# A change to a kernel

A Trainium2 kernel in raw Bass. Each change is traced through the code before it is run; then its result is given, and at the end why.

## The inputs

From the reference program:

~~~python
kernel_name = 'mk_decoder_postln_d2_seqx_r8_daa6f8'
~~~

The reference program's inputs, by name, type and shape:

~~~text
x: float32 [64, 64, 128]
ctx_1024: float32 [64, 64, 128]
mask_BxS2_bk0: bool [64, 64]
L0_attn_Wq: float32 [128, 128]
L0_attn_bq: float32 [128]
L0_attn_Wk: float32 [128, 128]
L0_attn_bk: float32 [128]
L0_attn_Wv: float32 [128, 128]
L0_attn_bv: float32 [128]
L0_attn_Wo: float32 [128, 128]
L0_attn_bo: float32 [128]
L0_attn_rel_bias: float32 [16, 257]
L0_xattn_Wq: float32 [128, 128]
L0_xattn_Wk: float32 [128, 128]
L0_xattn_Wv: float32 [128, 128]
L0_xattn_Wo: float32 [128, 128]
L0_ffn_Ws1: float32 [128, 64]
L0_ffn_Ws2: float32 [64, 128]
L0_ffn_W1: float32 [8, 128, 64]
L0_ffn_W2: float32 [8, 64, 128]
L0_ffn_Wr: float32 [128, 8]
L1_attn_proj_mat: float32 [8, 128]
L1_attn_Wq: float32 [128, 128]
L1_attn_bq: float32 [128]
L1_attn_Wk: float32 [128, 128]
L1_attn_bk: float32 [128]
L1_attn_Wv: float32 [128, 128]
L1_attn_bv: float32 [128]
L1_attn_Wo: float32 [128, 128]
L1_attn_bo: float32 [128]
L1_xattn_g1: float32 [128]
L1_xattn_b1: float32 [128]
L1_xattn_g2: float32 [128]
L1_xattn_b2: float32 [128]
L1_xattn_Wq: float32 [128, 1024]
L1_xattn_Wkv: float32 [128, 2048]
L1_xattn_Wout: float32 [1024, 128]
L1_ffn_norm1_w: float32 [128]
L1_ffn_w1: float32 [512, 128]
L1_ffn_act_scale: float32 [1]
L1_ffn_act_bias: float32 [1]
L1_ffn_norm2_w: float32 [512]
L1_ffn_w2: float32 [128, 512]
~~~

## The kernel

This version passes the check below. Parts that the changes do not touch are left out, as marked.

~~~python
from contextlib import ExitStack
import numpy as np
import concourse.bass as bass
from concourse import mybir
F32 = mybir.dt.float32
BF16 = mybir.dt.bfloat16
I32 = mybir.dt.int32
ALU = mybir.AluOpType
ACT = mybir.ActivationFunctionType
AX = mybir.AxisListType
P = 128
S = 64
B = 64
H = 16
DH = 8
NT = B * S // P
T = 4
# ... lines 18 to 22 left out
CONST = {"ident": P, "headmask": H, "cos": S, "sin": S}
# ... lines 24 to 37 left out
class Count:
    def __init__(self, i, per):
        self.i, self.per = i, per
    def __call__(self, n):
        assert 1 <= n <= self.per
        return self.i * self.per + n
# ... lines 44 to 53 left out
def residual_step(nc, c, norm, step, tile, t, branch, x):
    step(nc.vector.tensor_tensor(norm.sums[:, t, :], branch, x, ALU.add))
# ... lines 56 to 58 left out
def residual_group(nc, c, norm, step, i, branch, x):
    step(nc.vector.tensor_tensor(norm.sums[:, :, :], branch, x, ALU.add))
    for t in range(T):
        last = nc.vector.bn_stats(norm.stats[:, t, :], norm.sums[:, t, :])
# ... lines 63 to 65 left out
        last = nc.vector.bn_aggr(norm.moments[:, t, :], norm.stats[:, t, :])
# ... lines 67 to 70 left out
def attention_phase(nc, ctx, c, name, cross):
    sb = lambda n, shape, dt=F32: ctx.enter_context(nc.sbuf_tensor(f"{name}_{n}", shape, dt))
# ... lines 73 to 75 left out
    stream, moments, rstd, ps = c["stream"], c["moments"], c["rstd"], c["psum"]
    pre = "c_" if cross else "a_"
    scale = float(DH) ** -0.5
# ... lines 79 to 95 left out
    names = ("staged xT_ps xT_sb proj_ps proj_sb v_ps v_sb kx scores softening shifted exped pT_ps pT_sb pv_ps inverse "
# ... lines 97 to 99 left out
    with nc.Block() as block:
# ... lines 101 to 108 left out
        def _(pe):
            def columns_of(g):
                pe.wait_ge(s["staged"], Count(g, 1)(1))
                for t in range(T):
                    last = nc.tensor.transpose(ps[:, 0, t * P:(t + 1) * P], xs[:, t, :], k("ident"))
                last.then_inc(s["xT_ps"], 1)
# ... lines 115 to 119 left out
            def project_in(g):
                pe.wait_ge(s["xT_sb"], Count(g, 1)(1))
# ... lines 122 to 129 left out
            def values(g):
# ... lines 131 to 136 left out
                last.then_inc(s["v_ps"], 1)
            def scores(g, t):
# ... lines 139 to 142 left out
                elif t == 1:
                    pe.wait_ge(s["v_sb"], Count(g, 1)(1))
# ... lines 145 to 208 left out
        def _(act):
            def columns_of(g):
                act.wait_ge(s["xT_ps"], Count(g, 1)(1))
                nc.scalar.copy(xT[:, :], ps[:, 0, :]).then_inc(s["xT_sb"], 1)
# ... lines 213 to 215 left out
            def project_in(g):
                if not cross:
                    act.wait_ge(s["proj_ps"], Count(g, 1)(1))
                    nc.scalar.activation(KT[:, :], ps[:, 0, :], ACT.Identity, bias=w("a_bk")).then_inc(s["proj_sb"], 1)
                    nc.scalar.activation(QT[:, :], ps[:, 1, :], ACT.Identity, bias=c["bq_scaled"][:, :],
                                         scale=scale).then_inc(s["proj_sb"], 1)
            def exponent(g, t):
                act.wait_ge(s["shifted"], Count(g, T)(t + 1))
                nc.scalar.activation(prob[:, t % 2, :, :], prob[:, t % 2, :, :], ACT.Exp,
                                     scale=scale if cross else 1.0).then_inc(s["exped"], 1)
# ... lines 226 to 253 left out
        def _(dve):
            def stage(g):
                for t in range(T):
                    tile = g * T + t
                    last = nc.vector.tensor_scalar(xs[:, t, :], stream[:, bass.ds(tile, 1), :],
                                                   moments[:, bass.ds(tile, 1), 0], rstd[:, bass.ds(tile, 1)],
                                                   ALU.subtract, ALU.mult)
                last.then_inc(s["staged"], 1)
                dve.wait_ge(s["staged"], Count(g, 1)(1))
                if cross:
                    nc.vector.tensor_scalar(stream[:, bass.ds(g * T, T), :], xs[:, :, :], 1.0, None, ALU.mult)
                else:
                    nc.vector.tensor_tensor(stream[:, bass.ds(g * T, T), :], xs[:, :, :],
                                            w("a_bo").unsqueeze(1).to_broadcast([P, T, P]), ALU.add)
            def rope(g):
                dve.wait_ge(s["proj_ps"], Count(g, 1)(1))
                for n, tab in enumerate(("cos", "sin", "cos", "sin")):
# ... lines 271 to 274 left out
            def values(g):
                dve.wait_ge(s["v_ps"], Count(g, 1)(1))
                for q in range(2):
                    for par in range(2):
# ... lines 279 to 282 left out
                        else:
                            bv = w("a_bv")[par * S:(par + 1) * S, :].rearrange("p (j e d) -> p j e d", e=2, d=DH)[:, :, par, :]
                            last = nc.vector.tensor_tensor(dst, src, bv.unsqueeze(1).to_broadcast([S, 4, PAIRS, DH]), ALU.add)
                last.then_inc(s["v_sb"], 1)
            def soften(g, t):
# ... lines 288 to 292 left out
                if not cross:
                    step(nc.vector.tensor_tensor(prob[:, t % 2, :, :], sc, c["relbias"][:, :, :], ALU.add))
                    sc = prob[:, t % 2, :, :]
                step(nc.vector.tensor_reduce(top[:, t % 2, :], sc, AX.X, ALU.max))
                nc.vector.tensor_tensor(prob[:, t % 2, :, :], sc, top[:, t % 2, :].unsqueeze(2).to_broadcast([P, H, S]),
                                        ALU.subtract).then_inc(s["shifted"], 1)
# ... lines 299 to 339 left out
        def _(pool):
            def keys(g, t):
                if t == 0:
                    if cross:
                        pool.wait_ge(s["roped"], Count(g, 1)(1))
                        nc.gpsimd.tensor_tensor(KT[:, :], ropes[:, 2, :], ropes[:, 3, :], ALU.add).then_inc(s["proj_sb"], 1)
                        nc.gpsimd.tensor_tensor(QT[:, :], ropes[:, 0, :], ropes[:, 1, :], ALU.add).then_inc(s["proj_sb"], 1)
# ... lines 347 to 364 left out
def stage_tiles(nc, c, xs, i):
    for t in range(T):
        tile = i * T + t
        last = nc.vector.tensor_scalar(xs[:, t, :], c["stream"][:, bass.ds(tile, 1), :], c["moments"][:, bass.ds(tile, 1), 0],
                                       c["rstd"][:, bass.ds(tile, 1)], ALU.subtract, ALU.mult)
    return last
def experts_phase(nc, ctx, c, name):
    sb = lambda n, shape, dt=F32: ctx.enter_context(nc.sbuf_tensor(f"{name}_{n}", shape, dt))
    s = {n: c["sem"](f"{name}_{n}") for n in (
        "staged xT_ps xT_sb logits_ps pad_zero gap expgap prob up pick relu_done gated hidden down_ps down_sb y_ps "
        "steps tile_done turn_done").split()}
    w, ps = c["w"], c["psum"]
# ... lines 377 to 384 left out
    with nc.Block() as block:
        @block.tensor
        def _(pe):
            pe.wait_ge(s["pad_zero"], 1)
            with pe.Fori(0, G) as i:
                one, up, down = Count(i, 1), Count(i, C + 1), Count(i, C)
                pe.wait_ge(s["staged"], one(1))
                for t in range(T):
                    last = nc.tensor.transpose(ps[:, 0, t * P:(t + 1) * P], xs[:, t, :], c["const"]("ident"))
                last.then_inc(s["xT_ps"], 1)
                pe.wait_ge(s["xT_sb"], one(1))
# ... lines 396 to 414 left out
                raise_(1)
                pick(0)
                pick(1)
                for n in range(C + 1):
                    if n + 2 < C + 1:
                        raise_(n + 2)
                    if n + 2 < C:
                        pick(n + 2)
                    pe.wait_ge(s["hidden"], up(n + 1))
                    last = nc.tensor.matmul(ps[:, 6, :], w("e_w2")[:, n * P:(n + 1) * P], hid[:, n, :],
                                            start=(n == 0), stop=(n == C))
                last.then_inc(s["down_ps"], 1)
                pe.wait_ge(s["down_sb"], one(1))
                for t in range(T):
                    last = nc.tensor.transpose(ps[:, 7, t * P:(t + 1) * P], yT[:, t * P:(t + 1) * P], c["const"]("ident"))
                last.then_inc(s["y_ps"], 1)
                pe.wait_ge(s["turn_done"], one(1))
        @block.scalar
        def _(act):
            with act.Fori(0, G) as i:
                one, up, down = Count(i, 1), Count(i, C + 1), Count(i, C)
                act.wait_ge(s["xT_ps"], one(1))
                nc.scalar.copy(xT[:, :], ps[:, 0, :]).then_inc(s["xT_sb"], 1)
                act.wait_ge(s["gap"], one(1))
                nc.scalar.activation(gap[:, :], gap[:, :], ACT.Exp).then_inc(s["expgap"], 1)
                def relu_of(n):
                    rows = P if n < C else F
                    act.wait_ge(s["up"], up(n + 1))
                    if 2 <= n < C:
                        act.wait_ge(s["gated"], down(n - 1))
                    nc.scalar.activation(relu[0:rows, n % 2, :], ps[0:rows, 2 + n % 2, :], ACT.Relu).then_inc(s["relu_done"], 1)
                relu_of(0)
                for n in range(C + 1):
                    if n + 1 <= C:
                        if n + 1 == C:
                            act.wait_ge(s["gated"], down(C - 1))
                        relu_of(n + 1)
                    if n < C:
                        act.wait_ge(s["gated"], down(n + 1))
                        nc.scalar.activation(hid[:, n, :], gated[:, n % 2, :], ACT.Square).then_inc(s["hidden"], 1)
                    else:
                        act.wait_ge(s["relu_done"], up(C + 1))
                        nc.scalar.activation(hid[0:F, n, :], relu[0:F, n % 2, :], ACT.Square).then_inc(s["hidden"], 1)
                act.wait_ge(s["down_ps"], one(1))
                nc.scalar.copy(yT[:, :], ps[:, 6, :]).then_inc(s["down_sb"], 1)
                act.wait_ge(s["turn_done"], one(1))
        @block.vector
        def _(dve):
            nc.vector.memset(hid[:, C, :], 0.0).then_inc(s["pad_zero"], 1)
            with dve.Fori(0, G) as i:
                one, up, down = Count(i, 1), Count(i, C + 1), Count(i, C)
                step = Chain(dve, s["steps"], i, STEPS)
                stage_tiles(nc, c, xs, i).then_inc(s["staged"], 1)
                dve.wait_ge(s["logits_ps"], one(1))
                nc.vector.tensor_scalar(logits[:, :, :], ps[:, 1, 0:T * E].rearrange("p (t e) -> p t e", e=E), 1.0, None, ALU.mult)
                for t in range(T):
                    last = nc.vector.max(best[:, t, :], ps[:, 1, t * E:(t + 1) * E])
                step(last)
                nc.vector.tensor_tensor(gap[:, :], best[:, :, 1], best[:, :, 0], ALU.subtract).then_inc(s["gap"], 1)
                step(nc.vector.tensor_tensor(chosen[:, :, :], logits[:, :, :], best[:, :, 0:1].to_broadcast([P, T, E]), ALU.is_equal))
                dve.wait_ge(s["expgap"], one(1))
                step(nc.vector.tensor_scalar(gap[:, :], gap[:, :], 1.0, None, ALU.add))
                step(nc.vector.reciprocal(gap[:, :], gap[:, :]))
                step(nc.vector.tensor_scalar(gap[:, :], gap[:, :], 1.0, None, ALU.is_ge))
                nc.vector.tensor_tensor(prob[:, :, :, :], chosen[:, :, :].unsqueeze(3).to_broadcast([P, T, E, F]),
                                        gap[:, :].unsqueeze(2).unsqueeze(3).to_broadcast([P, T, E, F]), ALU.mult).then_inc(s["prob"], 1)
                for n in range(C):
                    dve.wait_ge(s["relu_done"], up(n + 1))
                    dve.wait_ge(s["pick"], down(n + 1))
                    if n >= 2:
                        dve.wait_ge(s["hidden"], up(n - 1))
                    nc.vector.tensor_tensor(gated[:, n % 2, :], ps[:, 4 + n % 2, :], relu[:, n % 2, :], ALU.mult).then_inc(s["gated"], 1)
                for t in range(T):
                    if t == 0:
                        dve.wait_ge(s["y_ps"], one(1))
                    residual_step(nc, c, norm, step, i * T + t, t, ps[:, 7, t * P:(t + 1) * P], xs[:, t, :]).then_inc(s["tile_done"], 1)
                dve.wait_ge(s["tile_done"], Count(i, T)(T))
                assert step.n == STEPS, step.n
                keep_moments(nc, c, norm, i).then_inc(s["turn_done"], 1)
                dve.wait_ge(s["turn_done"], one(1))
# ... lines 495 to 501 stand in the diff
    Q4 = H // 4
    UNIT = 1024
    KU = H * M // UNIT
    UPG = T * KU + Q4 * 2
    MAGIC = 1.5 * 2.0 ** 23
    TWO_PI, HALF_PI = 6.2831850, 1.5707962
    xs, xT, norm = sb("xs", [P, T, P]), sb("xT", [P, T * P]), Norm(sb)
# ... lines 509 to 514 stand in the diff
    kvs = sb("kvs", [P, Q4, 2, M])
    kvm = sb("kvm", [P, T, Q4, 2, P])
    oT, yT = sb("oT", [P, Q4, T * P]), sb("yT", [P, T * P])
    half_pi, qb, vb = sb("half_pi", [P, 1]), sb("qb", [P, 1]), sb("vb", [P, P])
    kb = sb("kb", [P, 1])
    turn_scale = float(DH) ** -0.5 / (2 * np.pi)
    with nc.Block() as block:
        @block.tensor
        def _(pe):
            def columns_of(g):
                pe.wait_ge(s["staged"], Count(g, 1)(1))
                for t in range(T):
                    last = nc.tensor.transpose(ps[:, 6, t * P:(t + 1) * P], xs[:, t, :], c["const"]("ident"))
                last.then_inc(s["xT_ps"], 1)
            def keys_and_values(g):
                pe.wait_ge(s["xT_sb"], Count(g, 1)(1))
                nc.tensor.matmul(ps[:, 7, :], w("f_wk"), xT[:, :], start=True, stop=True).then_inc(s["k_ps"], 1)
                for t in range(T):
                    last = nc.tensor.matmul(ps[:, 6, t * P:(t + 1) * P], xT[:, t * P:(t + 1) * P], w("f_wv"), start=True, stop=True)
                last.then_inc(s["v_ps"], 1)
            def queries(g):
                pe.wait_ge(s["k_sb"], Count(g, 1)(1))
                nc.tensor.matmul(ps[:, 7, :], w("f_wq"), xT[:, :], start=True, stop=True).then_inc(s["q_ps"], 1)
            def angles(g, n):
                unit = Count(g, UPG)
                if n == 0:
                    pe.wait_ge(s["k_sb"], Count(g, 1)(1))
                if n == T * KU:
                    pe.wait_ge(s["q_sb"], Count(g, 1)(1))
                if n >= 2:
                    pe.wait_ge(s["reduced"], unit(n - 1))
                for q in range(2):
                    out = ps[:, 2 * (n % 2) + q, :]
                    if n < T * KU:
                        t, u = divmod(n, KU)
                        h = u * 8 + q * 4
                        last = nc.tensor.matmul(out, kT[:, t * P:(t + 1) * P], projX[:, h:h + 4, :], start=True, stop=True)
                    else:
                        last = nc.tensor.matmul(out, projX[:, 2 * (n - T * KU) + q, :], qT[:, :], start=True, stop=True)
                last.then_inc(s["z_ps"], 1)
            def key_values(g, t):
                if t >= 1:
                    pe.wait_ge(s["kv_sb"], Count(g, T)(t))
                for u in range(KU):
                    pe.wait_ge(s["feats"], Count(g, UPG)(t * KU + u + 1))
                    if t == 0 and u == 0:
                        pe.wait_ge(s["v_sb"], Count(g, 1)(1))
                    for h in range(8 * u, 8 * u + 8):
                        q, r = divmod(h, 4)
                        last = nc.tensor.matmul(ps[32 * r:32 * r + 32, 4 + q // 2, (q % 2) * 256:(q % 2 + 1) * 256],
                                                vS[:, t, h, :], feats[:, (t * KU + u) % 2, h % 8, :, :], start=True, stop=True)
                last.then_inc(s["kv_ps"], 1)
            def turn_key_values(g, t):
                pe.wait_ge(s["kv_sb"], Count(g, T)(t + 1))
                if t >= 1:
                    pe.wait_ge(s["kvT_sb"], Count(g, T)(t))
                for q in range(Q4):
                    for e in range(2):
                        n = 2 * q + e
                        last = nc.tensor.transpose(ps[:, 6 + n // 4, (n % 4) * P:(n % 4 + 1) * P], kvs[:, q, e, :], c["const"]("ident"))
                last.then_inc(s["kvT_ps"], 1)
            def outputs(g, q):
                pe.wait_ge(s["feats"], Count(g, UPG)(T * KU + 2 * q + 2))
                if q == 0:
                    pe.wait_ge(s["kvT_sb"], Count(g, T)(T))
                if q >= 2:
                    pe.wait_ge(s["o_sb"], Count(g, Q4)(q - 1))
                for t in range(T):
                    for e in range(2):
                        for r in range(4):
                            last = nc.tensor.matmul(ps[32 * r:32 * r + 32, 4 + q % 2, t * P:(t + 1) * P],
                                                    kvm[:, t, q, e, 32 * r:32 * r + 32], qf[:, q % 2, r, e, t * P:(t + 1) * P],
                                                    start=(e == 0), stop=(e == 1))
                last.then_inc(s["o_ps"], 1)
            def combine(g):
                for par in range(2):
                    for q in range(Q4):
                        if par == 0:
                            pe.wait_ge(s["o_sb"], Count(g, Q4)(q + 1))
                        at = (par * Q4 + q) * P
                        toks = oT[:, q, :].rearrange("p (t b s) -> p t b s", b=2, s=S)[:, :, par, :]
                        last = nc.tensor.matmul(ps[:, 6, par * 256:(par + 1) * 256], w("f_wo")[:, at:at + P], toks,
                                                start=(q == 0), stop=(q == Q4 - 1))
                last.then_inc(s["y_ps"], 1)
                pe.wait_ge(s["yT_sb"], Count(g, 1)(1))
                for t in range(T):
                    last = nc.tensor.transpose(ps[:, 7, t * P:(t + 1) * P], yT[:, t * P:(t + 1) * P], c["const"]("ident"))
                last.then_inc(s["yt_ps"], 1)
            def main(g, ahead):
                for t in range(T):
                    angles(g, 2 * t + 2)
                    key_values(g, t)
                    angles(g, 2 * t + 3)
                    if t >= 1:
                        turn_key_values(g, t - 1)
                turn_key_values(g, T - 1)
                for q in range(Q4):
                    for n in (T * KU + 2 * q + 2, T * KU + 2 * q + 3):
                        if n < UPG:
                            angles(g, n)
                        elif ahead:
                            pe.wait_ge(s["reduced"], Count(g, UPG)(n - 1))
                            angles(g + 1, n - UPG)
                    if ahead and q == 0:
                        pe.wait_ge(s["kvT_sb"], Count(g, T)(T))
                        columns_of(g + 1)
                    if ahead and q == 1:
                        keys_and_values(g + 1)
                    if ahead and q == 2:
                        queries(g + 1)
                    outputs(g, q)
                if ahead:
                    pe.wait_ge(s["v_sb"], Count(g + 1, 1)(1))
                    pe.wait_ge(s["q_sb"], Count(g + 1, 1)(1))
                combine(g)
                if ahead:
                    pe.wait_ge(s["out_read"], Count(g, 1)(1))
            pe.wait_ge(s["consts"], 6)
            columns_of(0)
            keys_and_values(0)
            queries(0)
            angles(0, 0)
            angles(0, 1)
            with pe.Fori(0, G - 1) as g:
                main(g, True)
            main(G - 1, False)
        @block.scalar
        def _(act):
            nc.scalar.mul(qb[:, :], w("f_bq"), turn_scale).then_inc(s["consts"], 1)
            nc.scalar.mul(kb[:, :], w("f_bk"), turn_scale).then_inc(s["consts"], 1)
            nc.scalar.mul(vb[:, :], w("f_bv"), 1.0 / M).then_inc(s["consts"], 1)
            act.wait_ge(s["consts"], 6)
# ... lines 647 to 652 stand in the diff
                if n < T * KU:
                    if n >= 2 and n % KU == 0:
                        act.wait_ge(s["kv_ps"], Count(g, T)(n // KU))
                    sin, cos = feats[:, n % 2, :, 1, :], feats[:, n % 2, :, 0, :]
                    view = lambda a: a.rearrange("p (h m) -> p h m", m=M)
                else:
                    v = n - T * KU
                    if v >= 4 and v % 2 == 0:
                        act.wait_ge(s["o_ps"], Count(g, Q4)(v // 2 - 1))
# ... lines 662 to 668 stand in the diff
                act.wait_ge(s["kv_ps"], Count(g, T)(t + 1))
                if t >= 1:
                    act.wait_ge(s["kvT_ps"], Count(g, T)(t))
# ... lines 672 to 677 stand in the diff
                    if ahead and n == T * KU + 1:
                        columns_of(g + 1)
                act.wait_ge(s["y_ps"], Count(g, 1)(1))
                nc.scalar.copy(yT[:, :].rearrange("p (t b s) -> p b t s", b=2, s=S),
                               ps[:, 6, :].rearrange("p (b t s) -> p b t s", b=2, s=S)).then_inc(s["yT_sb"], 1)
            columns_of(0)
            with act.Fori(0, G - 1) as g:
                main(g, True)
            main(G - 1, False)
        @block.vector
        def _(dve):
            nc.vector.memset(half_pi[:, :], HALF_PI).then_inc(s["consts"], 1)
            nc.vector.memset(vS[:, :, :, :], 0.0).then_inc(s["consts"], 1)
            dve.wait_ge(s["consts"], 6)
            def stage(g):
                stage_tiles(nc, c, xs, g).then_inc(s["staged"], 1)
                dve.wait_ge(s["staged"], Count(g, 1)(1))
                nc.vector.tensor_tensor(c["stream"][:, bass.ds(g * T, T), :], xs[:, :, :],
                                        w("f_bo").unsqueeze(1).to_broadcast([P, T, P]), ALU.add)
            def keys(g):
                dve.wait_ge(s["k_ps"], Count(g, 1)(1))
                nc.vector.tensor_scalar(kT[:, :], ps[:, 7, :], turn_scale, kb[:, :], ALU.mult, ALU.add).then_inc(s["k_sb"], 1)
            def values(g):
                dve.wait_ge(s["v_ps"], Count(g, 1)(1))
                for b in range(2):
                    half = slice(b * S, (b + 1) * S)
                    last = nc.vector.scalar_tensor_tensor(
                        vS[half, :, :, b * DH:(b + 1) * DH], ps[half, 6, :].rearrange("p (t h d) -> p t h d", h=H, d=DH), 1.0 / M,
                        vb[half, :].rearrange("p (h d) -> p h d", d=DH).unsqueeze(1).to_broadcast([S, T, H, DH]), ALU.mult, ALU.add)
                last.then_inc(s["v_sb"], 1)
            def queries(g):
# ... lines 709 to 721 stand in the diff
            def keep_kv(g, t):
                dve.wait_ge(s["kvT_ps"], Count(g, T)(t + 1))
                nc.vector.tensor_copy(kvm[:, t, :, :, :], ps[:, 6:8, :].rearrange("p a (b e m) -> p (a b) e m", b=2, e=2)).then_inc(s["kvT_sb"], 1)
            def keep_o(g, q):
                dve.wait_ge(s["o_ps"], Count(g, Q4)(q + 1))
                nc.vector.tensor_copy(oT[:, q, :], ps[:, 4 + q % 2, :]).then_inc(s["o_sb"], 1)
            def main(g, ahead):
                for n in range(2, UPG + (2 if ahead else 0)):
                    if n < UPG:
                        reduce_(g, n, Count(g, UPG)(n + 1))
                    else:
                        dve.wait_ge(s["feats"], Count(g, UPG)(n - 1))
                        reduce_(g + 1, n - UPG, Count(g + 1, UPG)(n - UPG + 1))
                    if n < T * KU and n % 2 == 1 and n >= 5:
                        keep_kv(g, (n - 5) // 2)
                    v = n - T * KU
                    if v == 0:
                        keep_kv(g, T - 2)
                        if ahead:
                            stage(g + 1)
                    if v == 2:
                        keep_kv(g, T - 1)
                    if ahead and v == 5:
                        keys(g + 1)
                        values(g + 1)
                    if v >= 4 and v % 2 == 0 and v < 8:
                        keep_o(g, v // 2 - 2)
                    if ahead and v == 7:
                        queries(g + 1)
                keep_o(g, Q4 - 2)
                keep_o(g, Q4 - 1)
                dve.wait_ge(s["yt_ps"], Count(g, 1)(1))
                residual_group(nc, c, norm, Chain(dve, s["steps"], g, 3), g, ps[:, 7, :].rearrange("p (t d) -> p t d", d=P),
                               c["stream"][:, bass.ds(g * T, T), :]).then_inc(s["out_read"], 1)
            stage(0)
            keys(0)
            values(0)
            queries(0)
            reduce_(0, 0, 1)
            reduce_(0, 1, 2)
            with dve.Fori(0, G - 1) as g:
                main(g, True)
            main(G - 1, False)
        @block.gpsimd
        def _(pool):
            nc.gpsimd.tensor_tensor(projX[:, :, :], w("f_proj").unsqueeze(1).to_broadcast([P, H, M]),
                                    c["const"]("headmask").unsqueeze(2).to_broadcast([P, H, M]), ALU.mult).then_inc(s["consts"], 1)
def latents_phase(nc, ctx, c, name):
    sb = lambda n, shape, dt=F32: ctx.enter_context(nc.sbuf_tensor(f"{name}_{n}", shape, dt))
    s = {n: c["sem"](f"{name}_{n}") for n in (
        "mats_in ab_ps ab_sb stats2 root2 ctx_in prep prep_steps consts staged scaled latT_ps latT_sb ctxT_ps XT_sb X_ps X_sb "
        "th_ps th_sb th16 rough top diag scores exped sums share px_ps px_sb recip y_ps yT_sb yt_ps steps out_read prep0 prep1 prep2 taken XT16").split()}
    w, ps = c["w"], c["psum"]
    norm = Norm(sb)
    lat, cx = sb("lat", [P, T, P]), sb("cx", [P, T, P])
    momc = sb("momc", [P, NT, 2])
    rstd2, rstdc = sb("rstd2", [P, NT]), sb("rstdc", [P, NT])
    keep, drop, bias = sb("keep", [P, NT]), sb("drop", [P, NT]), sb("bias", [P, B])
    A, N = sb("A", [P, H, P]), sb("N", [P, H, P])
    ident, ident16 = c["const"]("ident"), c["ident16"]
    ones16, ones32 = sb("ones16", [P, P], BF16), sb("ones32", [P, P])
    with ExitStack() as early:
        load = lambda n, shape, dt=F32: early.enter_context(nc.sbuf_tensor(f"{name}_{n}", shape, dt))
        mats = load("mats", [P, 4, PAIRS, P])
        cs = load("cs", [P, NT, P])
        mask = load("mask", [P, NT + B], mybir.dt.uint8)
        stats, momt = load("stats2", [P, T, 6]), load("momt", [P, T, 2])
        with nc.Block() as block:
            @block.sync
            def _(sp):
                sp.dma_start(mats[:, :, :, :], c["l_mats"]).then_inc(s["mats_in"], 16)
                sp.dma_start(mask[:, :], c["mask"]).then_inc(s["mats_in"], 16)
                sp.dma_start(cs[:, :, :], c["ctx"]).then_inc(s["ctx_in"], 16)
            @block.tensor
            def _(pe):
                pe.wait_ge(s["mats_in"], 32)
                for h in range(H):
                    if h == 8:
                        pe.wait_ge(s["ab_sb"], 4)
                    par = h % 2
# ... lines 802 to 808 left out
            def _(act):
                for q in range(2):
                    act.wait_ge(s["ab_ps"], q + 1)
                    for par in range(2):
                        heads = slice(8 * q + par, 8 * q + 8, 2)
                        nc.scalar.activation(A[:, heads, :], ps[:, par, :].rearrange("p (h d) -> p h d", d=P), ACT.Copy,
                                             scale=0.125).then_inc(s["ab_sb"], 1)
# ... lines 816 to 820 left out
            def _(dve):
# ... lines 822 to 825 left out
                nc.vector.tensor_scalar(drop[:, :], mask[:, 0:NT], -1.0, 1.0, ALU.mult, ALU.add)
                nc.vector.tensor_scalar(bias[:, :], mask[:, NT:NT + B], 1e30, 1e30, ALU.mult, ALU.subtract)
# ... lines 828 to 831 left out
                nc.vector.tensor_scalar(rstd2[:, :], rstd2[:, :], LN_EPS, None, ALU.add)
# ... lines 833 to 844 left out
                nc.vector.tensor_scalar(rstdc[:, :], momc[:, :, 1], LN_EPS, None, ALU.add).then_inc(s["stats2"], 1)
# ... lines 846 to 865 left out
    with nc.Block() as block:
# ... lines 867 to 873 left out
        def _(pe):
            def heads(g, gathered):
                one, head = Count(g, 1), Count(g, H)
                pe.wait_ge(s["staged"], one(1))
# ... lines 878 to 970 left out
        def _(act):
# ... lines 972 to 982 left out
            def main(g):
                batch = Count(g, GB)
                for b in range(GB):
# ... lines 986 to 988 left out
                    nc.scalar.activation(prob[:, b % 4, :, :], ps[:, 2:4, :], ACT.Exp,
                                         bias=bias_now[:, b:b + 1]).then_inc(s["exped"], 1)
# ... lines 991 to 1001 left out
        def _(dve):
            def prepare(g, after):
# ... lines 1004 to 1006 left out
                for t in range(T):
                    tile = g * T + t
                    nc.vector.tensor_scalar(lat[:, t, :], c["stream"][:, bass.ds(tile, 1), :], c["moments"][:, bass.ds(tile, 1), 0],
                                            rstd2[:, bass.ds(tile, 1)], ALU.subtract, ALU.mult)
                    nc.vector.tensor_scalar(xs[:, t, :], c["stream"][:, bass.ds(tile, 1), :], c["moments"][:, bass.ds(tile, 1), 0],
                                            c["rstd"][:, bass.ds(tile, 1)], ALU.subtract, ALU.mult)
                for t in range(T):
                    tile = g * T + t
                    last = nc.vector.tensor_scalar(cx[:, t, :], craw[:, t, :], momc[:, bass.ds(tile, 1), 0],
                                                   rstdc[:, bass.ds(tile, 1)], ALU.subtract, ALU.mult)
# ... lines 1017 to 1064 left out
            nc.vector.tensor_scalar(bias_now[:, :], bias[:, 0:GB], 1.0, None, ALU.mult)
            heads(0, None)
            start(0)
            with dve.Fori(0, G - 1) as g:
                main(g, True)
                dve.wait_ge(s["exped"], Count(g, GB)(GB))
                nc.vector.tensor_scalar(bias_now[:, :], bias[:, bass.ds((g + 1) * GB, GB)], 1.0, None, ALU.mult)
# ... lines 1072 to 1079 left out
        def _(pool):
            wide = lambda a: a.unsqueeze(1).to_broadcast([P, T, P])
            group = lambda a, g: a[:, bass.ds(g * T, T)].unsqueeze(2).to_broadcast([P, T, P])
            def prepare(g, part):
# ... lines 1084 to 1088 left out
                elif part == 2:
                    pool.wait_ge(s["prep0"], Count(g, 1)(1))
                    nc.gpsimd.tensor_tensor(lat[:, :, :], gx[:, 0, :, :], wide(w("l_b2")), ALU.add)
                elif part == 3:
                    nc.gpsimd.tensor_tensor(cx[:, :, :], gx[:, 1, :, :], wide(w("l_b1")), ALU.add).then_inc(s["prep1"], 1)
# ... lines 1094 to 1098 left out
                elif part == 6:
                    pool.wait_ge(s["prep2"], Count(g, 1)(1))
                    nc.gpsimd.tensor_tensor(cx[:, :, :], gx[:, 0, :, :], gx[:, 1, :, :], ALU.add).then_inc(s["staged"], 1)
# ... lines 1102 to 1135 left out
def bitlinear_phase(nc, ctx, c, name):
    sb = lambda n, shape, dt=F32: ctx.enter_context(nc.sbuf_tensor(f"{name}_{n}", shape, dt))
    s = {n: c["sem"](f"{name}_{n}") for n in (
        "mags mag_ps quant ws_ready staged ss1 root1 x_ready x_ps x_sb h_ps r_sb h_sb g_sb ss2 root2 q_ready q_ps q_sb y_ps "
        "tile_done turn_done steps wsteps taken out1").split()}
    w, ps = c["w"], c["psum"]
    HID = 512
    HC = HID // P
    MAGIC = 1.5 * 2.0 ** 23
# ... lines 1145 to 1157 left out
    def quantise(link, values, out, scales, deqs, biggest, width, weight_mean):
# ... lines 1159 to 1166 left out
        return nc.vector.tensor_scalar(out, values, MAGIC, MAGIC, ALU.add, ALU.subtract)
    with nc.Block() as block:
        def down(pe, per_tile, t):
            pe.wait_ge(s["q_sb"], per_tile(t + 1))
# ... lines 1171 to 1176 left out
        def _(pe):
# ... lines 1178 to 1180 left out
            with pe.Fori(0, G) as i:
# ... lines 1182 to 1191 left out
                for t in range(T):
                    if t >= 2:
                        pe.wait_ge(s["q_sb"], per_tile(t - 1))
# ... lines 1195 to 1197 left out
                    last.then_inc(s["q_ps"], 1)
# ... lines 1199 to 1203 left out
        def _(act):
            with act.Fori(0, G) as i:
                one, per_tile = Count(i, 1), Count(i, T)
                act.wait_ge(s["staged"], one(1))
# ... lines 1208 to 1211 left out
                nc.scalar.activation(ss1[:, :], ss1[:, :], ACT.Sqrt, bias=eps[:, :], scale=1.0 / P).then_inc(s["root1"], 1)
                act.wait_ge(s["x_ps"], one(1))
                nc.scalar.copy(xiT[:, :], ps[:, 0, :]).then_inc(s["x_sb"], 1)
                for t in range(T):
                    act.wait_ge(s["h_ps"], per_tile(t + 1))
                    nc.scalar.activation(r[:, t, :], ps[:, 1 + t, :], ACT.Relu, scale=deq[:, t:t + 1]).then_inc(s["r_sb"], 1)
# ... lines 1218 to 1226 left out
                nc.scalar.activation(ss2[:, :], ss2[:, :], ACT.Sqrt, bias=eps[:, :], scale=1.0 / HID).then_inc(s["root2"], 1)
                for t in range(T):
                    act.wait_ge(s["q_ps"], per_tile(t + 1))
                    nc.scalar.copy(hiT[:, t % 2, :], ps[:, 5 + t % 2, :]).then_inc(s["q_sb"], 1)
                act.wait_ge(s["turn_done"], one(1))
        @block.vector
        def _(dve):
# ... lines 1234 to 1236 left out
            for n in range(2):
                last = nc.vector.tensor_reduce(mags[:, n:n + 1], raw[n], AX.X, ALU.add, apply_absolute_value=True)
# ... lines 1239 to 1245 left out
            early(nc.vector.tensor_scalar(wtmp[:, :, :], wtmp[:, :, :], MAGIC, MAGIC, ALU.add, ALU.subtract))
            nc.vector.tensor_scalar(wq[:, :, :], wtmp[:, :, :], -1.0, 1.0, ALU.max, ALU.min).then_inc(s["quant"], 1)
            dve.wait_ge(s["quant"], 1)
            with dve.Fori(0, G) as i:
# ... lines 1250 to 1252 left out
                stage_tiles(nc, c, xs, i).then_inc(s["staged"], 1)
# ... lines 1254 to 1258 left out
                for t in range(T):
                    dve.wait_ge(s["h_sb"], per_tile(t + 1))
                    nc.vector.tensor_scalar(hh[:, t, :], r[:, t, :], w("b_as"), w("b_ab"), ALU.mult, ALU.add).then_inc(s["g_sb"], 1)
# ... lines 1262 to 1274 left out
def norm_phase(nc, ctx, c, name):
# ... lines 1276 to 1278 left out
    with nc.Block() as block:
        @block.vector
        def _(dve):
            nc.vector.tensor_scalar(rstd[:, :], c["moments"][:, :, 1], LN_EPS, None, ALU.add).then_inc(var_ready, 1)
# ... lines 1283 to 1288 left out
def output_phase(nc, ctx, c, out):
# ... lines 1290 to 1293 left out
    with nc.Block() as block:
        @block.vector
        def _(dve):
            with dve.Fori(0, NT) as i:
                nc.vector.tensor_scalar(y[:, bass.ds(i, 1), :], c["stream"][:, bass.ds(i, 1), :], c["moments"][:, bass.ds(i, 1), 0],
                                        c["rstd"][:, bass.ds(i, 1)], ALU.subtract, ALU.mult).then_inc(normed, 1)
# ... lines 1300 to 1305 left out
def build(nc, ins, out, upto=6, start=0):
# ... lines 1307 to 1309 left out
    with ExitStack() as ctx:
        sb = lambda n, shape, dt=F32: ctx.enter_context(nc.sbuf_tensor(n, shape, dt))
# ... lines 1312 to 1357 left out
        for n, phase in enumerate(phases[:upto]):
# ... lines 1359 to 1362 left out
            with ExitStack() as own:
                phase(own)
                norm_phase(nc, own, c, f"n{n}")
                phase_end()
        early_room.close()
        with ExitStack() as own:
            output_phase(nc, own, c, out)
def laid_out(inp):
# ... lines 1371 to 1406 left out
    t = {
        "ident": np.eye(P), "headmask": np.arange(P)[:, None] // DH == np.arange(H), "cos": np.cos(angle),
        "sin": np.where(d[:, None] < DH // 2, -np.sin(angle), np.sin(angle)),
# ... lines 1410 to 1427 left out
~~~

## The check

Each version is built for the chip and then run in the instruction-level simulator with its race detector on. The run must end, and the outputs must be finite and agree with the reference within bounds. A version can fail by a data race, a semaphore race, a deadlock, NaN or inf, wrong values, a read of memory that it has not written, or a refusal by the build. The simulator fills memory that was never written with NaN and refuses most reads of bytes that still belong to an earlier tile.

## Change 1, to the kernel above

~~~diff
--- before.py
+++ after.py
@@ -495,7 +495,7 @@
 def fourier_phase(nc, ctx, c, name):
     sb = lambda n, shape, dt=F32: ctx.enter_context(nc.sbuf_tensor(f"{name}_{n}", shape, dt))
     s = {n: c["sem"](f"{name}_{n}") for n in (
-        "consts staged xT_ps xT_sb k_ps k_sb v_ps v_sb q_ps q_sb z_ps reduced rounded wrapped feats kv_ps kv_sb kvT_ps kvT_sb o_ps o_sb "
+        "consts staged xT_ps xT_sb k_ps k_sb v_ps v_sb q_ps q_sb z_ps reduced rounded whole wrapped feats kv_ps kv_sb kvT_ps kvT_sb o_ps o_sb "
         "y_ps yT_sb yt_ps steps out_read").split()}
     w, ps = c["w"], c["psum"]
     M = 128
@@ -509,6 +509,8 @@
     qT, kT = sb("qT", [P, T * P]), sb("kT", [P, T * P])
     projX = sb("projX", [P, H, M])
     vS = sb("vS", [P, T, H, 32])
+    rounded = sb("rounded", [P, UNIT])
+    BY_SCALAR = (2, 5, 8, 10, 12, 14)
     whole, frac, wrap = sb("whole", [P, UNIT]), sb("frac", [P, 2, UNIT]), sb("wrap", [P, 2, UNIT])
     feats = sb("feats", [P, 2, 8, 2, M])
     qf = sb("qf", [P, 2, 4, 2, T * P])
@@ -647,6 +649,13 @@
             def columns_of(g):
                 act.wait_ge(s["xT_ps"], Count(g, 1)(1))
                 nc.scalar.copy(xT[:, :], ps[:, 6, :]).then_inc(s["xT_sb"], 1)
+            def round_(g, n):
+                unit = Count(g, UPG)
+                act.wait_ge(s["z_ps"], unit(n + 1))
+                if n > BY_SCALAR[0]:
+                    act.wait_ge(s["reduced"], unit(max(m for m in BY_SCALAR if m < n) + 1))
+                nc.scalar.activation(rounded[:, :], ps[:, 2 * (n % 2):2 * (n % 2) + 2, :].rearrange("p a b -> p (a b)"),
+                                     ACT.Copy, bias=MAGIC).then_inc(s["rounded"], 1)
             def features(g, n):
                 unit = Count(g, UPG)
                 act.wait_ge(s["reduced"], unit(n + 1))
@@ -662,7 +671,7 @@
                     h = (v % 2) * 2
                     sin, cos = qf[:, (v // 2) % 2, h:h + 2, 1, :], qf[:, (v // 2) % 2, h:h + 2, 0, :]
                     view = lambda a: a.rearrange("p (h m) -> p h m", h=2)
-                nc.scalar.activation(sin, view(frac[:, n % 2, :]), ACT.Sin, scale=TWO_PI)
+                nc.scalar.activation(sin, view(frac[:, n % 2, :]), ACT.Sin, scale=-TWO_PI if n in BY_SCALAR else TWO_PI)
                 act.wait_ge(s["wrapped"], unit(n + 1))
                 nc.scalar.activation(cos, view(wrap[:, n % 2, :]), ACT.Sin, bias=half_pi[:, :], scale=-TWO_PI).then_inc(s["feats"], 1)
             def keep_kv(g, t):
@@ -672,6 +681,8 @@
                 nc.scalar.copy(kvs[:, :, :, :], ps[:, 4:6, :].rearrange("p a (b e m) -> p (a b) e m", b=2, e=2)).then_inc(s["kv_sb"], 1)
             def main(g, ahead):
                 for n in range(UPG):
+                    if n + 2 in BY_SCALAR:
+                        round_(g, n + 2)
                     features(g, n)
                     if n <= T * KU and n % 2 == 0 and n >= 2:
                         keep_kv(g, n // 2 - 1)
@@ -709,13 +720,21 @@
                 dve.wait_ge(s["q_ps"], Count(g, 1)(1))
                 nc.vector.tensor_scalar(qT[:, :], ps[:, 7, :], turn_scale, qb[:, :], ALU.mult, ALU.add).then_inc(s["q_sb"], 1)
             def reduce_(g, n, unit):
-                dve.wait_ge(s["z_ps"], unit)
                 z = ps[:, 2 * (n % 2):2 * (n % 2) + 2, :].rearrange("p a b -> p (a b)")
-                nc.vector.tensor_scalar(whole[:, :], z, MAGIC, MAGIC, ALU.add, ALU.subtract).then_inc(s["rounded"], 1)
-                dve.wait_ge(s["rounded"], unit)
+                if n in BY_SCALAR:
+                    dve.wait_ge(s["rounded"], Count(g, len(BY_SCALAR))(BY_SCALAR.index(n) + 1))
+                else:
+                    dve.wait_ge(s["z_ps"], unit)
+                    own = Count(g, UPG - len(BY_SCALAR))(n + 1 - sum(m < n for m in BY_SCALAR))
+                    nc.vector.tensor_scalar(whole[:, :], z, MAGIC, MAGIC, ALU.add, ALU.subtract).then_inc(s["whole"], 1)
+                    dve.wait_ge(s["whole"], own)
                 if n >= 2:
                     dve.wait_ge(s["feats"], Count(g, UPG)(n - 1))
-                nc.vector.tensor_tensor(frac[:, n % 2, :], z, whole[:, :], ALU.subtract).then_inc(s["reduced"], 1)
+                if n in BY_SCALAR:
+                    nc.vector.scalar_tensor_tensor(frac[:, n % 2, :], rounded[:, :], MAGIC, z, ALU.subtract, ALU.subtract
+                                                   ).then_inc(s["reduced"], 1)
+                else:
+                    nc.vector.tensor_tensor(frac[:, n % 2, :], z, whole[:, :], ALU.subtract).then_inc(s["reduced"], 1)
                 dve.wait_ge(s["reduced"], unit)
                 nc.vector.tensor_scalar(wrap[:, n % 2, :].bitcast(I32), frac[:, n % 2, :].bitcast(I32), 0x7FFFFFFF, None,
                                         ALU.bitwise_and).then_inc(s["wrapped"], 1)
~~~

### Trace

1. Hunks in the diff's order.
 - Hunk 1 adds a semaphore `whole` to the list in `fourier_phase`.
 - Hunk 2 adds SBUF `rounded` [P, 1024] fp32 (4096 bytes per partition) and `BY_SCALAR = (2, 5, 8, 10, 12, 14)`.
 - Hunk 3 adds `round_` on ScalarE: waits on `z_ps` and `reduced`, reads PSUM banks 0-1 or 2-3, writes `rounded`, increments `s["rounded"]`.
 - Hunk 4 negates the scale of the sine for units in `BY_SCALAR`.
 - Hunk 5 calls `round_(g, n + 2)` ahead of `features(g, n)` in ScalarE's `main`.
 - Hunk 6 splits `reduce_` on VectorE: units in `BY_SCALAR` wait on `rounded` and use `scalar_tensor_tensor`; the others keep the old pair of instructions, now counted by `whole`.

2. Constants: KU = 16*128/1024 = 2, T*KU = 8, Q4 = 4, UPG = 8 + 8 = 16. `BY_SCALAR` has 6 units, leaving 10 for VectorE.

3. Do the new counts agree? `own` uses per 10. Unit 0 gives 1, unit 1 gives 2, unit 3 gives 4-1 = 3, unit 4 gives 4, unit 6 gives 7-2 = 5, unit 9 gives 10-3 = 7, unit 15 gives 16-6 = 10. Units 0 and 1 of turn g+1 come through `reduce_(g + 1, ...)` with 10(g+1)+1 and +2. `rounded` takes values 1 to 6 per turn, in the order of `BY_SCALAR`. Both counters match their increments.

4. Is the new arithmetic right? ScalarE writes z + MAGIC, rounded to fp32. VectorE forms (rounded - MAGIC) - z, which is the negative of the former z - whole. The sine's scale becomes `-TWO_PI`, which restores the sign. The wrap clears the sign bit, so the cosine input is unchanged. The scale is selected by `n`, the same unit index as in `reduce_`. Values agree.

5. Are the operands legal? `round_` is a ScalarE read of two PSUM banks with an fp32 result into SBUF; ScalarE may read PSUM. The `scalar_tensor_tensor` has one SBUF tensor and one PSUM tensor, so it keeps the Trainium skill's PSUM rule that a VectorE instruction takes at most one tensor input from PSUM. An immediate bias on ScalarE is an allowed operand form. The added 4096 bytes cannot be weighed against a total whose earlier allocations are left out.

6. Can `rounded` be overwritten too early? For unit 5, `round_` waits for `reduced` 16g+3, the increment of the VectorE instruction that read unit 2's copy. For unit 8 it waits for 16g+6. For unit 2 no such wait stands, yet the last reader was unit 14 of turn g-1, and `features(g-1, 15)` already waited for `reduced` 16(g-1)+16 on the same queue. Closed by that wait.

7. Can two engines meet in a z bank? ScalarE reads unit 2 in banks 0-1 after `z_ps` 16g+3. VectorE reads those banks for unit 2 only after `rounded`, and unit 0's read ended before TensorE wrote unit 2, through `pe.wait_ge(s["reduced"], unit(n - 1))`. Unit 4 goes into banks 0-1 only after `reduced` 16g+3. No overlap follows.

8. Does the early position of `round_` in ScalarE's queue leave all waits reachable? Its order in turn 0 is: `round_(2)`, `features(0)`, `features(1)`, `features(2)`, `round_(5)`, `features(3)`, then `features(4)`, with `keep_kv` calls between, and so on. TensorE's order is: prologue angles 0 and 1; then t = 0: `angles(2)`, `key_values(0)`, `angles(3)`; t = 1: `angles(4)`, `key_values(1)`, `angles(5)`, `turn_key_values(0)`; t = 2: `angles(6)`, `key_values(2)`, `angles(7)`.

9. First trip: `round_(0, 2)` waits for `z_ps` 3. TensorE's `angles(0, 2)` stands before `key_values(0, 0)` and waits only for `reduced` 1, which VectorE's prologue supplies. ScalarE gets past it, then `features(0)` and `features(1)` raise `feats` to 2. `key_values(0, 0)` needs 1 and 2, so TensorE moves on to angles 3 and 4. `angles(4)` needs `reduced` 3, and VectorE's unit 2 has `rounded` 1 and `feats` 1, so it arrives.

10. Next trip: ScalarE runs `features(2)`, raising `feats` to 3, and `keep_kv(0, 0)`, whose `kv_ps` 1 is available. At n = 3, `n + 2` is 5, in `BY_SCALAR`, so `round_(0, 5)` comes first. It executes `act.wait_ge(s["z_ps"], unit(n + 1))` with value 6. The sixth increment of `z_ps` belongs to `angles(0, 5)`.

11. TensorE reaches `angles(0, 5)` only after `key_values(0, 1)`. There `pe.wait_ge(s["feats"], Count(g, UPG)(t * KU + u + 1))` asks for 1*2+0+1 = 3, then for 1*2+1+1 = 4. The fourth increment of `feats` is the cosine in `features(0, 3)`, behind `round_(0, 5)` in ScalarE's queue. So ScalarE waits for `z_ps` 6 from TensorE, and TensorE waits for `feats` 4 from ScalarE.

12. Could another line supply either value? `z_ps` is raised only in `angles`, once per unit, and `feats` only once per `features`. VectorE completes units 3 and 4 at most and raises neither. The Trainium skill on PSUM states ScalarE's queue is strict FIFO, and that TensorE's matmuls start and complete in program order, so nothing skips ahead. The cycle has no exit.

13. Remaining places: units 8, 10, 12 and 14 have even indices. `round_(8)` stands before `features(6)`, and `angles(8)` stands before `key_values(3)`, so that one would be reachable. The odd unit 5 is the one placed behind a consumer of features 3.

14. Weighing: counts, signs, buffer reuse and bank order hold. The cycle of steps 10 and 11 is met in the first turn of the Fourier phase on every schedule, before any value from it could be compared. The forecast is a deadlock.

Verdict before the run: it deadlocks (chance of passing: 3 in 100).

### Result

The version deadlocked.

~~~text
DeadlockException: Deadlock detected!
simulate(): machine quiescent with 40 timeline(s) still parked — deadlock:
  Core 0: ACT waits for PE, PE waits for ACT.
  The program has branches, so an instruction said to be still to come may never run.
  Core 0: ACT is stuck at I-2904 (EventSemaphore, just before kernel.py:657): f_z_ps (
~~~

## Trying a fix

Step 11 found it: line 657 is `round_`'s activation, stuck on `f_z_ps`, with the value cut off. A repair must put `round_` behind `features(g, n)` and `keep_kv`. Unit 10 needs both: `angles(g, 10)` follows `turn_key_values(g, 3)`, whose `kv_sb` comes after `features(g, 8)`.

~~~diff
--- before.py
+++ after.py
@@ -682,9 +682,9 @@
             def main(g, ahead):
                 for n in range(UPG):
-                    if n + 2 in BY_SCALAR:
-                        round_(g, n + 2)
                     features(g, n)
                     if n <= T * KU and n % 2 == 0 and n >= 2:
                         keep_kv(g, n // 2 - 1)
+                    if n + 2 in BY_SCALAR:
+                        round_(g, n + 2)
                     if ahead and n == T * KU + 1:
                         columns_of(g + 1)
~~~

`features(g, 3)` now supplies `feats` 4 before `round_(g, 5)`, and `keep_kv(g, 3)` supplies `kv_sb` 4 before `round_(g, 10)`. Units 2, 8, 12 and 14 also find their `angles` reachable, and `columns_of(g + 1)` still follows `round_(g, 10)`. Counts, signs and space stay as they were. The reuse of `rounded` keeps its `reduced` waits. What remains is an ordering or value fault that the deadlock hid, which seems unlikely. Chance of passing: 91 in 100.

The patched version passed the check.

The run confirms that with `round_` behind `features` and `keep_kv` no deadlock, race or wrong value shows; the patched version was not run on a chip. It tests units 5 and 10 only together. The patch removes both cycles and gives up `round_`'s place ahead of `features(g, n)`, also for units 2, 8, 12 and 14; it still stands ahead of `features(g, n + 1)`. "A repair must put" is too strong: by the printed waits, issuing `angles(g, 5)` before `key_values(g, 1)` and `angles(g, 10)` before `turn_key_values(g, 3)` in TensorE's `main` would also break both cycles. That was not run.

## Why change 1 failed

A wait placed ahead on an in-order queue is safe when none of the work that leads to its increment needs something behind it. The order comes from the code's waits and the Trainium skill's PSUM page: ScalarE is strict FIFO, and matmuls keep program order. A chip would hang as well. Before the change `features(g, 3)` waited for its own unit's reduction, with no look-ahead to unit 5.

The trace in hindsight. The forecast was right. Steps 10 and 11 decided it, and both hold. The message names the engines, the line and the semaphore, but its value is cut off, so that the stuck unit is 5 follows from these steps.

Step 13 is false in "The odd unit 5 is the one placed behind a consumer of features 3", if read as the only misplaced unit, and in letting unit 10 pass by its even index. Unit 10 closes a second cycle, through the copy in `keep_kv(g, 3)`, which the failing run never reached. The patched version issues that copy before `round_(g, 10)`. Only unit 8 was traced there; units 12 and 14 are reachable, since `outputs(g, 0)` and `outputs(g, 1)` need `feats` 10 and 12, which `features(g, 9)` and `features(g, 11)` supply ahead of them.

The SBUF total in step 5 rested on left-out allocations; the run reached simulation, so space did not refuse the build.

To carry over. When a change puts a look-ahead wait in front of existing work on an in-order queue, find the producer of every looked-ahead unit and check each wait before it, including those on copies as well as features. Do this for each unit in the list, not just up to the first cycle.
